# A change to a kernel

A Trainium2 kernel in Tile. Each change is traced through the code before it is run; then its result is given, and at the end why.

## The inputs

From the reference program:

~~~python
kernel_name = 'mk_adaln_attn_ffn_d1_seqx_r4_d3fd16'
~~~

The reference program's inputs, by name, type and shape:

~~~text
x: float32 [4, 512, 512]
fside_BxSxS_0: float32 [4, 512, 512]
cond_512: float32 [4, 128]
L0_cond_w: float32 [512]
L0_cond_u: float32 [512]
L0_attn_W_qkvz: float32 [12288, 512]
L0_attn_W_ba: float32 [64, 512]
L0_attn_conv_w: float32 [8192, 4]
L0_attn_dt_bias: float32 [32]
L0_attn_A_log: float32 [32]
L0_attn_norm_w: float32 [128]
L0_attn_W_out: float32 [512, 4096]
L0_cond2_w: float32 [512]
L0_cond2_u: float32 [512]
L0_ffn_weight: float32 [512, 512]
L0_ffn_bias: float32 [512]
~~~

## The kernel

This version passes the check below. Parts that the changes do not touch are left out, as marked.

~~~python
from contextlib import ExitStack
import concourse.bass as bass
import concourse.tile as tile
from concourse import mybir
from concourse.masks import make_identity
from concourse._compat import with_exitstack
F32 = mybir.dt.float32
I32 = mybir.dt.int32
AF = mybir.ActivationFunctionType
ALU = mybir.AluOpType
AX = mybir.AxisListType
PSUM = bass.MemoryType.PSUM
P = 128
EPS = 1e-6
BS = 32
GROUP = 4
AHEAD = 6
def bc(ap, axis, n):
    ap = ap.unsqueeze(axis)
    shape = list(ap.shape)
    shape[axis] = n
    return ap.to_broadcast(shape)
def backwards(ap):
    (ps, pn), (fs, fn) = ap.ap
    return bass.AP(ap.tensor, ap.offset + fs * (fn - 1), [[ps, pn], [-fs, fn]])
# ... lines 26 to 46 left out
):
    nc = tc.nc
    B, S, D = x.shape
    HV = A_log.shape[0]
    HQ = HV // 2
    HD = norm_w.shape[0]
    KT = D // P
    NC = S // P
    SLAB = 6 * HD
    NT = B * S
    class InOrder:
        def __init__(self, engine):
            self.engine = engine
        def __getattr__(self, name):
            op = getattr(self.engine, name)
            return lambda *args, **kw: tc.keep_in_program_order(op(*args, **kw))
    V, A, G, T, Q = (InOrder(e) for e in (nc.vector, nc.scalar, nc.gpsimd, nc.tensor, nc.sync))
    NB = P // BS
    NM = 2 * NC
    NU = B * HQ
    const = ctx.enter_context(tc.tile_pool(name="const", bufs=1))
    dram = ctx.enter_context(tc.tile_pool(name="dram", bufs=1, space=bass.MemoryType.DRAM))
    pp = ctx.enter_context(tc.tile_pool(name="pp", bufs=1, space=PSUM))
    banks = {"pp": 2, "pj": 3, "inv": 1, "st": 2}
    def bank(tag, name):
        return pp.tile([P, 512], F32, tag=tag, name=name, bufs=banks[tag])
    ident = const.tile([P, P], F32, name="ident")
    make_identity(nc, ident)
    ones = const.tile([P, P], F32, name="ones")
    G.memset(ones, 1.0)
    tri_le = const.tile([P, P], F32, name="tri_le")
# ... lines 78 to 82 left out
    tri_gt = const.tile([P, P], F32, name="tri_gt")
# ... lines 84 to 88 left out
    FAR = 1e30
    inv_t, inv_n = [], []
    for i in range(2):
        t = const.tile([P, NM, P], F32, name=f"inv_t{i}")
        G.memset(t, 0.0)
        inv_t.append(t)
        t = const.tile([2 * BS, NM, 3 * BS], F32, name=f"inv_n{i}")
        G.memset(t, 0.0)
        inv_n.append(t)
    wu = const.tile([P, 4, KT], F32, name="wu")
    for n, v in enumerate((w1, w2, u1, u2)):
        Q.dma_start(out=wu[:, n, :], in_=v.rearrange("(n p) -> p n", p=P))
    alog = const.tile([P, HV], F32, name="alog")
    Q.dma_start(out=alog, in_=A_log.partition_broadcast(P))
    dtb = const.tile([P, HV], F32, name="dtb")
    Q.dma_start(out=dtb, in_=dt_bias.partition_broadcast(P))
    nw = const.tile([P, 1], F32, name="nw")
    Q.dma_start(out=nw, in_=norm_w.rearrange("(p o) -> p o", o=1))
    base2 = dram.tile([B, KT, P, S], F32, name="base2")
    x1 = dram.tile([B, P, NC, D], F32, name="x1")
    wsc = dram.tile([HQ, SLAB // P, P, KT * P], F32, name="wsc")
    wosc = dram.tile([HQ, 2, P, D], F32, name="wosc")
    NG = (NU + GROUP - 1) // GROUP
    gsc = dram.tile([B, HQ, NC * 2 * P], F32, name="gsc")
    blocks_m = dram.tile([NG, GROUP, NB, NM, BS, BS], F32, name="blocks_m")
    blocks_n = dram.tile([NG, GROUP, NB, NM, BS, BS], F32, name="blocks_n")
    blocks_t = dram.tile([NG, GROUP, NB, NM, BS, BS], F32, name="blocks_t")
    with ExitStack() as main:
        bp = main.enter_context(tc.tile_pool(name="bp", bufs=2))
        wkp = main.enter_context(tc.tile_pool(name="wk", bufs=1))
        ld = main.enter_context(tc.tile_pool(name="ld", bufs=4))
        wp = main.enter_context(tc.tile_pool(name="wp", bufs=1))
        kp = main.enter_context(tc.tile_pool(name="kp", bufs=AHEAD + 2))
        mp = main.enter_context(tc.tile_pool(name="mp", bufs=AHEAD + 1))
        sp = main.enter_context(tc.tile_pool(name="sp", bufs=1))
        u1p = main.enter_context(tc.tile_pool(name="u1", bufs=1))
        u2p = main.enter_context(tc.tile_pool(name="u2", bufs=2))
        sm = main.enter_context(tc.tile_pool(name="sm", bufs=4))
        xs, cT, beta, gsum, eg = {}, {}, {}, {}, {}
        units = {}
        def unit(n):
            return (*divmod(n, HQ), units.setdefault(n, {}))
        first_raw = {}
        xs[0] = bp.tile([P, NC, D], F32, tag="x", name="x_0")
        for cb in range(KT):
            at = slice(cb * P, (cb + 1) * P)
            raw = ld.tile([P, NC, P], F32, tag="raw", name=f"raw_k_first_{cb}")
            for t, src in ((raw, fside), (xs[0][:, :, at], x)):
                A.dma_start(out=t, in_=src[0, :, at].rearrange("(c p) d -> p c d", p=P))
            first_raw[cb] = raw
        tf = const.tile([P, B], F32, name="tf")
        with tc.tile_pool(name="tcond", bufs=1) as tp:
            tcond = tp.tile([P, B, cond.shape[1]], F32, name="tcond")
# ... lines 142 to 146 left out
        half_tf = const.tile([P, B], F32, name="half_tf")
        V.tensor_scalar(half_tf, tf, 0.5, 0.5, ALU.mult, ALU.add)
        scale = const.tile([P, B], F32, name="scale")
        V.tensor_scalar(scale, tf, 0.2, 0.8, ALU.mult, ALU.add)
        ew = const.tile([P, 2, KT], F32, name="ew")
        A.activation(ew, wu[:, 0:2, :], AF.Exp)
        A.activation(ew, ew, AF.Exp, scale=-1.0)
        decay = const.tile([P, 2, KT, B], F32, name="decay")
        for n in range(2):
            V.tensor_tensor(decay[:, n], bc(ew[:, n, :], 2, B), bc(half_tf, 1, KT), ALU.mult)
        nea = const.tile([P, HV], F32, name="nea")
        A.activation(nea, alog, AF.Exp)
        V.tensor_scalar_mul(nea, nea, -1.0)
        def load_slice(w):
            b, d = w["b"], slice(w["cb"] * P, (w["cb"] + 1) * P)
            raw = w["raw"] = ld.tile([P, NC, P], F32, tag="raw", name=f"raw_{w['name']}")
            Q.dma_start(out=raw, in_=fside[b, :, d].rearrange("(c p) d -> p c d", p=P))
            if w["n"] == 0 and w["cb"] == 0:
                xs[b] = bp.tile([P, NC, D], F32, tag="x", name=f"x_{b}")
                Q.dma_start(out=xs[b], in_=x[b].rearrange("(c p) d -> p c d", p=P))
        def turn_slice(w, what):
            if what == "x" and w["n"]:
                return
            d = slice(w["cb"] * P, (w["cb"] + 1) * P)
            ps = w["ps_" + what] = bank("pj", f"ps_{what}_{w['name']}")
            for c in range(NC):
                raw = w["raw"][:, c, :] if what == "k" else xs[w["b"]][:, c, d]
                T.transpose(ps[:, c * P : (c + 1) * P], raw, ident)
        def wkv_start(n, b, cb, homes=None):
            w = {"n": n, "b": b, "cb": cb, "name": f"{n}_{b}_{cb}"}
            def tile_of(what):
                pool, tag = (homes or {}).get(what, (wkp, what))
                return pool.tile([P, S], F32, tag=tag, name=f"{what}_{w['name']}")
            w["tile"] = tile_of
            if n == 0 and cb == 0:
                cT[b] = bp.tile([P, KT, S], F32, tag="cT", name=f"cT_{b}")
            return w
        def wkv_copy(w):
            w["k"] = w["tile"]("k")
            A.copy(w["k"], w["ps_k"])
        def wkv_bound(w):
            n, cb, k = w["n"], w["cb"], w["k"]
            w["ek"] = w["tile"]("ek")
            V.tensor_scalar_min(w["ek"], k, 30.0)
            w["d"] = w["tile"]("d")
            V.tensor_scalar(w["d"], k, wu[:, 2 + n, cb : cb + 1], 30.0, ALU.add, ALU.min)
        def wkv_exp(w):
            A.activation(w["ek"], w["ek"], AF.Exp)
            A.activation(w["d"], w["d"], AF.Exp)
        def wkv_x(w):
            if w["n"] == 0:
                b, cb = w["b"], w["cb"]
                A.activation(cT[b][:, cb], w["ps_x"], AF.Exp, scale=-1.0)
        def wkv_mix(w):
            w["ekv"] = w["tile"]("ekv")
            G.tensor_tensor(w["ekv"], w["ek"], w["k"], ALU.mult)
            G.tensor_tensor(w["d"], w["d"], w["ek"], ALU.subtract)
        def wkv_scan(w, what, back):
            n, b, cb = w["n"], w["b"], w["cb"]
            dec = decay[:, n, cb, b : b + 1].to_broadcast([P, S])
            src = w["ek" if what == "d" else "ekv"]
            tag = "b" if back else {"d": "f", "n": "ek"}[what]
            t = w["tile"](tag)
            if back:
                V.tensor_tensor_scan(
                    backwards(t[:, :]), dec, backwards(src[:, :]), 0.0, ALU.mult, ALU.add
                )
            else:
                V.tensor_tensor_scan(t, dec, src, 0.0, ALU.mult, ALU.add)
            w[what + ("b" if back else "f")] = t
        def wkv_sum(w, what):
            f = w[what + "f"]
            G.tensor_tensor(f, f, w[what + "b"], ALU.add)
            if what == "n":
                G.tensor_tensor(w["d"], w["d"], w["k"], ALU.mult)
            G.tensor_tensor(f, f, w["d"], ALU.add)
        def wkv_under(w):
            den = w["df"]
            V.tensor_scalar_max(den, den, 1e-8)
            if w["n"] == 0:
                e = cT[w["b"]][:, w["cb"]]
                V.scalar_tensor_tensor(den, e, 1.0, den, ALU.add, ALU.mult)
        def wkv_over(w):
            V.reciprocal(w["df"], w["df"])
        def wkv_end(w):
            n, b, cb, num = w["n"], w["b"], w["cb"], w["nf"]
            dst = cT[b][:, cb] if n == 0 else num
            V.scalar_tensor_tensor(dst, num, scale[:, b : b + 1], w["df"], ALU.mult, ALU.mult)
            if n == 1:
                Q.dma_start(out=base2[b, cb], in_=num)
        def gates_product(g):
            b = g["b"]
            ps = bank("pj", f"ps_ba_{b}")
            ba = ps[:, : NC * 2 * HV].rearrange("p (c o) -> p c o", c=NC)
            for c in range(NC):
                for k in range(KT):
                    T.matmul(
                        ba[:, c, :], lhsT=cT[b][:, k, c * P : (c + 1) * P],
                        rhs=wbaT[:, k, :], start=(k == 0), stop=(k == KT - 1),
                    )
            g["ba"] = ps[:, : NC * 2 * HV].rearrange("p (c q f r) -> p c q f r", c=NC, f=2, r=2)
        def gates_tile(g, name, tag):
            t = wkp.tile([P, S], F32, tag=tag, name=f"sp_{name}_{g['b']}")
            return t[:, : NC * HV].rearrange("p (c h) -> p c h", c=NC)
        def gates_exp(g):
            b, ba = g["b"], g["ba"]
            beta[b] = bt = bp.tile([P, NC, HV], F32, tag="beta", name=f"beta_{b}")
# ... lines 254 to 281 left out
        def gates_sum(g):
            n = NC * HV
            ps = g["ps"] = bank("pj", f"ps_g_{g['b']}")
            flat = g["y"].rearrange("p c h -> p (c h)")
            for i, lhsT in enumerate((tri_le, tri_gt, ones)):
                T.matmul(ps[:, i * n : (i + 1) * n], lhsT=lhsT, rhs=flat, start=True, stop=True)
        def gates_keep(g):
            b, n, ps = g["b"], NC * HV, g["ps"]
            eg[b] = bp.tile([P, 3, NC, HV], F32, tag="eg", name=f"eg_{b}")
            A.activation(eg[b].rearrange("p a c h -> p (a c h)"), ps[:, : 3 * n], AF.Exp)
            gsum[b] = bp.tile([P, 2, NC, HV], F32, tag="gsum", name=f"gsum_{b}")
# ... lines 293 to 295 left out
            g["flat"] = wkp.tile([P, S], F32, tag="ekv", name=f"sp_f_{b}")
# ... lines 297 to 300 left out
        def gates_turn(g):
            g["pt"] = bank("pj", f"ps_gt_{g['b']}")
            T.transpose(g["pt"][: NC * HV, :P], g["flat"][:, : NC * HV], ident)
        def gates_rows(g):
            b, n = g["b"], NC * HV
            rows = wkp.tile([P, S], F32, tag="d", name=f"sp_r_{b}")
            A.copy(rows[:n, :P], g["pt"][:n, :P])
            Q.dma_start(out=gsc[b].rearrange("q (x t) -> (q x) t", t=P), in_=rows[:n, :P])
        def slab_start(n, r, home=None):
            b, hq, u = unit(n)
            tag, bufs = {0: ("wx", 3), 1: ("wk", 1), 2: ("wx", 3), 3: ("wx", 3)}.get(r, ("wz", 1))
            if home is not None:
                w = home.rearrange("p (k o) -> p k o", k=KT)
            elif r == 5:
                w = u["w4"]
            else:
                w = wp.tile([P, KT, (2 if r == 4 else 1) * P], F32, tag=tag, bufs=bufs, name=f"w_{n}_{r}")
            u[f"w{r}"] = w
            part = u[f"wpart{r}"] = w[:, :, P:] if r == 5 else w[:, :, :P]
            if b:
                Q.dma_start(out=part, in_=wsc[hq, r].rearrange("p (k o) -> p k o", k=KT))
                return
            raw = u[f"wraw{r}"] = ld.tile([P, D], F32, tag="raw", name=f"wraw_{n}_{r}")
            row = hq * SLAB + r * P
            Q.dma_start(out=raw, in_=W_qkvz[row : row + P, :])
        def slab_turn(n, r):
            b, hq, u = unit(n)
            if b == 0:
                ps = u[f"wps{r}"] = bank("pj", f"ps_w_{n}_{r}")
                for k in range(KT):
                    T.transpose(
                        ps[:, k * P : (k + 1) * P], u[f"wraw{r}"][:, k * P : (k + 1) * P], ident
                    )
        def slab_end(n, r):
            b, hq, u = unit(n)
            if b == 0:
                part = u[f"wpart{r}"]
                A.copy(part, u[f"wps{r}"].rearrange("p (k o) -> p k o", k=KT))
                if B > 1:
                    Q.dma_start(out=wsc[hq, r].rearrange("p (k o) -> p k o", k=KT), in_=part)
        def out_start(n, h):
            b, hq, u = unit(n)
            w = u[f"wo{h}"] = wp.tile([P, D], F32, tag="wo", bufs=2, name=f"wo_{n}_{h}")
            if b:
                Q.dma_start(out=w, in_=wosc[hq, h])
                return
            raw = u[f"woraw{h}"] = ld.tile([P, KT, P], F32, tag="raw", name=f"woraw_{n}_{h}")
            f = (2 * hq + h) * HD
            Q.dma_start(out=raw, in_=W_out[:, f : f + HD].rearrange("(n p) f -> p n f", p=P))
        def out_turn(n, h):
            b, hq, u = unit(n)
            if b == 0:
                ps = u[f"wops{h}"] = bank("pj", f"ps_wo_{n}_{h}")
                for k in range(KT):
                    T.transpose(ps[:, k * P : (k + 1) * P], u[f"woraw{h}"][:, k, :], ident)
        def out_end(n, h):
            b, hq, u = unit(n)
            if b == 0:
                A.activation(u[f"wo{h}"], u[f"wops{h}"], AF.Copy, scale=nw)
                if B > 1:
                    Q.dma_start(out=wosc[hq, h], in_=u[f"wo{h}"])
        def project(n, r, half):
            b, hq, u = unit(n)
            if half == 0:
                u[f"pp{r}"] = bank("pp", f"ps_p_{n}_{r}")
            for k in (2 * half, 2 * half + 1):
                T.matmul(
                    u[f"pp{r}"], lhsT=u[f"w{r}"][:, k, :], rhs=cT[b][:, k, :], start=(k == 0),
                    stop=(k == KT - 1),
                )
        def tap(n, r, back):
# ... lines 372 to 374 left out
            if back == 0:
                u[f"y{r}"] = y = u2p.tile([P, S], F32, tag="y", name=f"y_{n}_{r}")
# ... lines 377 to 383 left out
        def taps(n, r):
            for back in (1, 2, 3):
                tap(n, r, back)
        def silu(n, r):
            b, hq, u = unit(n)
            pool, tag = {0: (u2p, "q"), 1: (kp, "k"), 2: (u1p, "v"), 3: (u1p, "v")}[r]
            u[f"x{r}"] = pool.tile([P, S], F32, tag=tag, name=f"{tag}_{n}_{r}")
            A.activation(u[f"x{r}"], u[f"y{r}"], AF.Silu)
        def square(n, r):
            b, hq, u = unit(n)
            sq = u[f"sq{r}"] = u2p.tile([P, S], F32, tag="y", name=f"sq_{n}_{r}")
            A.activation(sq, u[f"x{r}"], AF.Square)
        def norms(n, r):
            b, hq, u = unit(n)
            ps = u[f"psn{r}"] = bank("pj", f"psn_{n}_{r}")
            for c in range(NC):
                T.matmul(
                    ps[c * 32 : (c + 1) * 32, :P], lhsT=ones[:, :32],
                    rhs=u[f"sq{r}"][:, c * P : (c + 1) * P], start=True, stop=True,
                )
        def norms_copy(n, r):
            b, hq, u = unit(n)
            t = u[f"sn{r}"] = sm.tile([P, P], F32, tag="sn", bufs=2, name=f"sn_{n}_{r}")
            A.copy(t, u[f"psn{r}"][:, :P])
        def norms_turn(n, r):
            b, hq, u = unit(n)
            ps = bank("pj", f"pss_{n}_{r}")
            T.transpose(ps[:, :P], u[f"sn{r}"], ident)
            u[f"pss{r}"] = ps[:, : P : P // NC]
        def root_start(v, n, name):
            y = sm.tile([P, n], F32, tag=f"rs_y{n}", name=f"rs_y_{name}")
            t = sm.tile([P, n], F32, tag=f"rs_t{n}", name=f"rs_t_{name}")
            V.tensor_single_scalar(t.bitcast(I32), v.bitcast(I32), 1, ALU.logical_shift_right)
            V.tensor_scalar(
                y.bitcast(I32), t.bitcast(I32), -1.0, float(0x5F3759DF), ALU.mult, ALU.add
            )
            return v, y, t
        def root(v, y, t):
            for _ in range(3):
                G.tensor_tensor(t, y, y, ALU.mult)
                G.tensor_tensor(t, t, v, ALU.mult)
                G.tensor_scalar(t, t, -0.5, 1.5, ALU.mult, ALU.add)
                G.tensor_tensor(y, y, t, ALU.mult)
        def gap_load(n, what):
            b, hq, u = unit(n)
            pool, tag = {"d": (mp, "M"), "t": (u2p, "at")}[what]
            dk = u[what] = pool.tile([P, NM, P], F32, tag=tag, name=f"dk{what}_{n}")
            Q.dma_start(
                out=dk.rearrange("p m t -> p (m t)"), in_=gsc[b, hq].partition_broadcast(P)
            )
        def gap_mask(n, what):
            dk = units[n][what]
            sign = 1 if what == "d" else -1
            G.affine_select(
                out=dk, in_=dk, compare_op=ALU.is_gt if sign > 0 else ALU.is_ge, fill=sign * FAR,
                base=0, pattern=[[0, NM], [-sign, P]], channel_multiplier=sign,
            )
        def gap_exp(n, what, part):
            b, hq, u = unit(n)
            dk = u[what]
            sign = 0 if what == "d" else 1
            for m in range(part * NM // 2, (part + 1) * NM // 2):
                A.activation(
                    dk[:, m, :], dk[:, m, :], AF.Exp, scale=2.0 * sign - 1.0,
                    bias=gsum[b][:, sign, m // 2, 2 * hq + m % 2 : 2 * hq + m % 2 + 1],
                )
        def key_norm(n):
            b, hq, u = unit(n)
            kn = sm.tile([P, NC], F32, tag="kn", name=f"kn_{n}")
            V.tensor_scalar_add(kn, u["pss1"], HD * EPS)
            u["kroot"] = root_start(kn, NC, f"k_{n}")
            u["rk"] = u["kroot"][1]
        def key_root(n):
            root(*units[n]["kroot"])
            key_factors(n)
        def key_factors(n):
            b, hq, u = unit(n)
            hs = slice(2 * hq, 2 * hq + 2)
            rk = u["rk"]
            br = u["br"] = kp.tile([P, NC, 2], F32, tag="br", name=f"br_{n}")
            G.tensor_tensor(br, beta[b][:, :, hs], bc(rk, 2, 2), ALU.mult)
            nbr = u["nbr"] = kp.tile([P, NC, 2], F32, tag="nbr", name=f"nbr_{n}")
            G.tensor_tensor(nbr, br, bc(rk, 2, 2), ALU.mult)
            G.tensor_scalar(nbr, nbr, -1.0, None, ALU.mult)
            nbe = u["nbe"] = kp.tile([P, NC, 2], F32, tag="nbe", name=f"nbe_{n}")
            G.tensor_tensor(nbe, nbr, eg[b][:, 0, :, hs], ALU.mult)
        def key_pairs(n):
            b, hq, u = unit(n)
            ps = u["kk"] = bank("inv", f"ps_kk_{n}").rearrange("p (c t) -> p c t", t=P)
            for c in range(NC):
                k = u["x1"][:, c * P : (c + 1) * P]
                T.matmul(ps[:, c], lhsT=k, rhs=k, start=True, stop=True)
        def key_matrix(n, part):
            b, hq, u = unit(n)
            M = u["d"]
            for c in (2 * part, 2 * part + 1):
                for h in range(2):
                    m = 2 * c + h
                    V.scalar_tensor_tensor(
                        M[:, m, :], u["kk"][:, c, :], u["nbr"][:, c, h : h + 1], M[:, m, :],
                        ALU.mult, ALU.mult,
                    )
        def key_blocks(n):
            M = units[n]["d"]
            g, i = divmod(n, GROUP)
            for d in range(NB):
                at = slice(d * BS, (d + 1) * BS)
                Q.dma_start(
                    out=blocks_m[g, i, d].rearrange("m i j -> i m j"), in_=M[at, :, at]
                )
        ROWS = "u d m i j -> (u d m) (i j)"
        group = {}
        def group_size(g):
            return min(GROUP, NU - g * GROUP) * NB * NM
        def group_load(g):
            size = group_size(g)
            L = group[g] = sp.tile([P, BS, BS], F32, tag="L", name=f"L_{g}")
            Q.dma_start(
                out=L[:size].rearrange("p i j -> p (i j)"), in_=blocks_m[g].rearrange(ROWS)[:size]
            )
        def group_step(g, j, E=G):
            size, L = group_size(g), group[g]
            left = BS - 1 - j
            t = sp.tile([P, BS * BS // 4], F32, tag="t", name=f"t_{g}_{j}")
            t = t[:, : left * j].rearrange("p (i j) -> p i j", j=j)
            E.tensor_tensor(
                t[:size], bc(L[:size, j + 1 :, j], 2, j), bc(L[:size, j, :j], 1, left), ALU.mult
            )
            E.tensor_tensor(L[:size, j + 1 :, :j], L[:size, j + 1 :, :j], t[:size], ALU.add)
            if j == BS - 2:
                E.memset(L.rearrange("p i j -> p (i j)")[:size, :: BS + 1], 1.0)
        def group_end(g):
            size, L = group_size(g), group.pop(g)
            Lt = sp.tile([P, BS, BS], F32, tag="Lt", name=f"Lt_{g}")
            A.copy(Lt[:size], L[:size].rearrange("p i j -> p j i"))
            for there, t in ((blocks_n, L), (blocks_t, Lt)):
                Q.dma_start(
                    out=there[g].rearrange(ROWS)[:size],
                    in_=t[:size].rearrange("p i j -> p (i j)"),
                )
        b0, b1, b2, b3 = (slice(d * BS, (d + 1) * BS) for d in range(NB))
        lo, hi = slice(0, 2 * BS), slice(2 * BS, 4 * BS)
        def inverse_load(n):
            b, hq, u = unit(n)
            Tt, Tn = u["Tt"], u["Tn"] = inv_t[n % 2], inv_n[n % 2]
            g, i = divmod(n, GROUP)
            for d, at in enumerate((b0, b1, b2, b3)):
                Q.dma_start(
                    out=Tt[at, :, at], in_=blocks_t[g, i, d].rearrange("m i j -> i m j")
                )
                if d < 3:
                    Q.dma_start(
                        out=Tn[b1 if d else b0, :, at],
                        in_=blocks_n[g, i, d].rearrange("m i j -> i m j"),
                    )
        def by_matrix(name):
            return bank("inv", name).rearrange("p (m t) -> p m t", m=NM)
        def inverse_1(n):
            b, hq, u = unit(n)
            M, Tt = u["d"], u["Tt"]
            ps = u["i"] = by_matrix(f"ps_i_{n}")
            for m in range(NM):
                for to, up, dn in ((b0, b0, b1), (b1, b2, b3)):
                    T.matmul(
                        ps[to, m, :BS], lhsT=M[dn, m, up], rhs=Tt[dn, m, dn], start=True, stop=True
                    )
        def inverse_1_end(n):
            b, hq, u = unit(n)
            u["nv"] = u1p.tile([2 * BS, NM, BS], F32, tag="nv", name=f"nv_{n}")
            V.tensor_copy(u["nv"], u["i"][lo, :, :BS])
        def inverse_2(n):
            b, hq, u = unit(n)
            Tn, nv = u["Tn"], u["nv"]
            ps = u["i"] = by_matrix(f"ps_j_{n}")
            for m in range(NM):
                for to, at, col in ((b0, b0, b0), (b2, b1, b2)):
                    T.matmul(
                        ps[to, m, :BS], lhsT=Tn[at, m, col], rhs=nv[at, m, :], start=True, stop=True
                    )
                T.matmul(
                    ps[b1, m, :BS], lhsT=nv[b0, m, :], rhs=Tn[b0, m, b0], start=True, stop=True
                )
        def inverse_2_end(n):
            b, hq, u = unit(n)
            Tt, Tn, ps = u["Tt"], u["Tn"], u["i"]
            V.tensor_copy(Tt[b2, :, b3], ps[b2, :, :BS])
            V.tensor_copy(Tn[b1, :, b0], ps[b1, :, :BS])
            V.tensor_copy(Tt[b0, :, b1], ps[b0, :, :BS])
        def inverse_3(n):
            b, hq, u = unit(n)
            ps = u["i"] = by_matrix(f"ps_i4_{n}")
            for m in range(NM):
                T.matmul(
                    ps[lo, m, :], lhsT=u["d"][hi, m, lo], rhs=u["Tt"][hi, m, hi],
                    start=True, stop=True,
                )
        def inverse_3_end(n):
            b, hq, u = unit(n)
            u["nw"] = u1p.tile([2 * BS, NM, 2 * BS], F32, tag="nw", name=f"nw_{n}")
            V.tensor_copy(u["nw"], u["i"][lo])
        def inverse_4(n):
            b, hq, u = unit(n)
            ps = u["i"] = by_matrix(f"ps_j4_{n}")
            for m in range(NM):
                T.matmul(
                    ps[lo, m, :], lhsT=u["Tn"][:, m, lo], rhs=u["nw"][:, m, :], start=True, stop=True
                )
        def inverse_4_end(n):
            b, hq, u = unit(n)
            V.tensor_copy(u["Tt"][lo, :, hi], u["i"][lo])
        def turn(n, r):
            b, hq, u = unit(n)
            ps = u[f"turn{r}"] = bank("pj", f"ps_{'kt' if r == 1 else 'v'}_{n}_{r}")
            for c in range(NC):
                tok = slice(c * P, (c + 1) * P)
                T.transpose(ps[:, tok], u[f"x{r}"][:, tok], ident)
        def turn_end(n, r):
            b, hq, u = unit(n)
            ps = u[f"turn{r}"]
            if r == 1:
                kt = u["kt"] = u1p.tile([P, NC, P], F32, tag="kt", name=f"kt_{n}")
                A.copy(kt.rearrange("p c d -> p (c d)"), ps)
                return
            if r == 2:
                u["vb"] = u2p.tile([P, NC, 2, HD], F32, tag="vb", name=f"vb_{n}")
# ... lines 609 to 613 left out
        def queries(n):
            b, hq, u = unit(n)
            ps = u["kq"] = bank("inv", f"ps_kq_{n}").rearrange("p (c t) -> p c t", t=P)
            for c in range(NC):
                tok = slice(c * P, (c + 1) * P)
                T.matmul(ps[:, c], lhsT=u["x1"][:, tok], rhs=u["x0"][:, tok], start=True, stop=True)
        def queries_end(n, part):
            b, hq, u = unit(n)
            two = u["t"][:, 4 * part : 4 * part + 4].rearrange("p (c h) t -> p c h t", c=2)
            V.tensor_tensor(two, bc(u["kq"][:, 2 * part : 2 * part + 2], 2, 2), two, ALU.mult)
        def query_norm(n):
            b, hq, u = unit(n)
            u["qe"] = sm.tile([P, NC], F32, tag="qe", name=f"qe_{n}")
            V.tensor_scalar(
                u["qe"], u["pss0"], HD * EPS, float(HD) * HD * EPS * EPS, ALU.mult, ALU.add
            )
        def z_product(n, j, half):
            b, hq, u = unit(n)
            if half == 0:
                u[f"z{j}"] = bank("pp", f"ps_z_{n}_{j}")
            c = 2 * j + half
            for k in range(KT):
                T.matmul(
                    u[f"z{j}"][:, half * 2 * HD : (half + 1) * 2 * HD],
                    lhsT=cT[b][:, k, c * P : (c + 1) * P], rhs=u["w4"][:, k, :],
                    start=(k == 0), stop=(k == KT - 1),
                )
        def z_silu(n, j):
            b, hq, u = unit(n)
            if j == 0:
                u["nz"] = u1p.tile([P, NC, 2, HD], F32, tag="nz", name=f"nz_{n}")
            A.activation(
                u["nz"][:, 2 * j : 2 * j + 2].rearrange("p c h d -> p (c h d)"), u[f"z{j}"], AF.Silu
            )
        def factor(n, what, c, h):
            b, hq, _ = unit(n)
            return eg[b][:, what, c, 2 * hq + h : 2 * hq + h + 1]
        def chunk_r(n, c):
            b, hq, u = unit(n)
            tok = slice(c * P, (c + 1) * P)
            ps = u["s"] = bank("st", f"ps_s_{n}_{c}").rearrange("p (n h d) -> p n h d", n=2, h=2)
            for i in (1, 0):
                T.matmul(ps[:, i], lhsT=u[f"x{i}"][:, tok], rhs=u["state"], start=True, stop=True)
        def chunk_r_end(n, c):
            b, hq, u = unit(n)
            u["r"] = u1p.tile([P, 2, HD], F32, tag="r", name=f"r_{n}_{c}")
            for h in range(2):
                V.scalar_tensor_tensor(
                    u["r"][:, h, :], u["s"][:, 1, h, :], u["nbe"][:, c, h : h + 1],
                    u["vb"][:, c, h, :], ALU.mult, ALU.add,
                )
        def chunk_q_end(n, c):
            b, hq, u = unit(n)
            u["qs"] = u1p.tile([P, 2, HD], F32, tag="qs", name=f"qs_{n}_{c}")
            for h in range(2):
                A.activation(
                    u["qs"][:, h, :], u["s"][:, 0, h, :], AF.Copy, scale=factor(n, 0, c, h)
                )
        def chunk_w(n, c):
            b, hq, u = unit(n)
            r = u["r"] if c else u["vb"][:, 0]
            u["pw"] = bank("st", f"ps_w_{n}_{c}").rearrange("p (n d) -> p n d", n=4)
            for h in range(2):
                T.matmul(
                    u["pw"][:, h, :], lhsT=u["Tt"][:, 2 * c + h, :], rhs=r[:, h, :],
                    start=True, stop=True,
                )
        def chunk_w_end(n, c):
            b, hq, u = unit(n)
            if c < NC - 1:
                u["wd"] = u2p.tile([P, 2, HD], F32, tag="wd", name=f"wd_{n}_{c}")
                for h in range(2):
                    A.activation(
                        u["wd"][:, h, :], u["pw"][:, h, :], AF.Copy, scale=factor(n, 1, c, h)
                    )
            u["w"] = u2p.tile([P, 2, HD], F32, tag="w", name=f"w_{n}_{c}")
            A.copy(u["w"], u["pw"][:, 0:2, :])
        def chunk_t(n, c):
            b, hq, u = unit(n)
            if c < NC - 1:
                u["pst"] = bank("st", f"ps_st_{n}_{c}").rearrange("p (n d) -> p n d", n=4)
                T.matmul(
                    u["pst"][:, 0:2, :], lhsT=u["kt"][:, c, :], rhs=u["wd"], start=True, stop=True
                )
            u["po"] = bank("st", f"ps_o_{n}_{c}").rearrange("p (n d) -> p n d", n=4)
            for h in range(2):
                T.matmul(
                    u["po"][:, h, :], lhsT=u["t"][:, 2 * c + h, :], rhs=u["w"][:, h, :],
                    start=True, stop=True,
                )
        def chunk_t_end(n, c):
            b, hq, u = unit(n)
            if c == 0:
                u["o"] = u2p.tile([P, NC, 2, HD], F32, tag="o", name=f"o_{n}")
                u["ms"] = sm.tile([P, NC, 2], F32, tag="ms", name=f"ms_{n}")
            if c < NC - 1:
                new = u2p.tile([P, 2, HD], F32, tag="state", name=f"state_{n}_{c}")
                if c:
                    for h in range(2):
# ... lines 713 to 715 left out
                        )
                else:
                    V.tensor_copy(new, u["pst"][:, 0:2, :])
                u["state"] = new
            if c:
                V.tensor_tensor(u["o"][:, c], u["po"][:, 0:2, :], u["qs"], ALU.add)
            else:
                V.tensor_copy(u["o"][:, c], u["po"][:, 0:2, :])
        def chunk_squares(n, c):
            b, hq, u = unit(n)
            for h in range(2):
                junk = u1p.tile([P, HD], F32, tag="junk", name=f"junk_{n}_{c}_{h}")
                A.activation(
                    junk, u["o"][:, c, h, :], AF.Square, accum_out=u["ms"][:, c, h : h + 1]
                )
        def out_norm(n):
            b, hq, u = unit(n)
            V.scalar_tensor_tensor(u["ms"], u["ms"], 1.0 / HD, bc(u["qe"], 2, 2), ALU.mult, ALU.add)
            u["oroot"] = root_start(u["ms"].rearrange("p c h -> p (c h)"), 2 * NC, f"o_{n}")
        def out_root(n):
            root(*units[n]["oroot"])
        def out_scale(n, h):
            b, hq, u = unit(n)
            f = u["oroot"][1]
            for c in range(NC):
                o = u["o"][:, c, h, :]
                V.scalar_tensor_tensor(
                    o, o, f[:, 2 * c + h : 2 * c + h + 1], u["nz"][:, c, h, :], ALU.mult, ALU.mult
                )
        def head_turn(n, h):
            b, hq, u = unit(n)
            ps = u["ps_h"] = bank("pj", f"ps_h_{n}_{h}")
            for c in range(NC):
                T.transpose(ps[:, c * P : (c + 1) * P], u["o"][:, c, h, :], ident)
        def head_end(n, h):
            b, hq, u = unit(n)
            if h == 0:
                u["hT"] = u1p.tile([P, 2, S], F32, tag="hT", name=f"hT_{n}")
            A.copy(u["hT"][:, h, :], u["ps_h"])
        def out_product(n, c):
            b, hq, u = unit(n)
            ps = u[f"out{c}"] = bank("pj", f"ps_out_{n}_{c}")
            for h in range(2):
                T.matmul(
                    ps, lhsT=u["hT"][:, h, c * P : (c + 1) * P], rhs=u[f"wo{h}"],
                    start=(h == 0), stop=(h == 1),
                )
        def out_add(n, c):
            b, hq, u = unit(n)
            V.tensor_tensor(xs[b][:, c], xs[b][:, c], u[f"out{c}"], ALU.add)
            if c == NC - 1:
                if hq == HQ - 1 and b < B - 1:
                    Q.dma_start(out=x1[b], in_=xs.pop(b))
                del units[n]
        last = {}
        def last_tile(what, shape, home):
            pool, tag = home
            last[what] = pool.tile(shape, F32, tag=tag, name=f"last_{what}")
        def last_start():
            last_tile("bias", [P, D], (kp, "k"))
            Q.dma_start(out=last["bias"], in_=ffn_b.partition_broadcast(P))
            last_tile("w", [P, KT, D], (bp, "cT"))
            last_tile("x", [P, NC, D], (bp, "x"))
        def fw_load(n):
            w = last["fw", n] = ld.tile([P, D], F32, tag="raw", name=f"fw_{n}")
            Q.dma_start(out=w, in_=ffn_w[n * P : (n + 1) * P, :])
        def fw_abs(n):
            ab = last["fa", n] = ld.tile([P, D], F32, tag="raw", name=f"fa_{n}")
            al = last["al", n] = sm.tile([P, 1], F32, tag="al", name=f"al_{n}")
            A.activation(ab, last["fw", n], AF.Abs, accum_out=al)
        def fw_sign(n):
            ab, al, w = last["fa", n], last["al", n], last["fw", n]
            V.tensor_scalar_mul(al, al, 1.0 / D)
            V.tensor_scalar(ab, w, 0.0, 2.0, ALU.is_ge, ALU.mult)
            V.tensor_scalar(ab, ab, -1.0, al, ALU.add, ALU.mult)
            V.tensor_tensor(ab, ab, w, ALU.subtract)
            V.tensor_tensor(ab, ab, w, ALU.add)
        def fw_turn(n):
            ps = last["fps", n] = bank("pj", f"ps_fw_{n}")
            for k in range(KT):
                T.transpose(ps[:, k * P : (k + 1) * P], last["fa", n][:, k * P : (k + 1) * P], ident)
        def fw_end(n):
            A.copy(
                last["w"][:, :, n * P : (n + 1) * P],
                last["fps", n].rearrange("p (k o) -> p k o", k=KT),
            )
        def last_base(b, half, fresh):
            if fresh:
                last_tile(f"c{half}", [P, 2, KT, P], (mp, "M"))
            for i in range(2):
                c = 2 * half + i
                Q.dma_start(
                    out=last[f"c{half}"][:, i],
                    in_=base2[b, :, :, c * P : (c + 1) * P].rearrange("k p t -> p k t"),
                )
        def last_load(b, c):
            Q.dma_start(out=last["x"][:, c], in_=x1[b, :, c])
        def last_x(b, c):
            return (xs[b] if b in xs else last["x"])[:, c]
        def last_turn(b, c):
            ps = last["ps", b, c] = bank("pj", f"ps_lx_{b}_{c}")
            for k in range(KT):
                T.transpose(
                    ps[:, k * P : (k + 1) * P], last_x(b, c)[:, k * P : (k + 1) * P], ident
                )
        def last_sigmoid(b, c):
            t = last["sg", b, c] = ld.tile([P, S], F32, tag="raw", name=f"sg_{b}_{c}")
            A.activation(t, last["ps", b, c], AF.Sigmoid)
        def last_mix(b, c):
            base = last[f"c{c // 2}"][:, c % 2].rearrange("p k t -> p (k t)")
            G.tensor_tensor(base, base, last["sg", b, c], ALU.mult)
            G.tensor_tensor(last_x(b, c), last_x(b, c), last["bias"], ALU.add)
        def last_product(b, c):
            ps = last["ps", b, c] = bank("pj", f"ps_f_{b}_{c}")
            for k in range(KT):
                T.matmul(
                    ps, lhsT=last[f"c{c // 2}"][:, c % 2, k, :], rhs=last["w"][:, k, :],
                    start=(k == 0), stop=(k == KT - 1),
                )
        def last_add(b, c):
            y = last_x(b, c)
            V.tensor_tensor(y, y, last["ps", b, c], ALU.add)
            Q.dma_start(out=out[b, c * P : (c + 1) * P, :], in_=y)
        K, F, C, O, W = AHEAD, 0, -1, -2, -3
        plan = [
# ... lines 841 to 859 left out
            [(chunk_t, C, 1), (inverse_3, F), ("gate", gates_turn), (chunk_t_end, C, 1), (head_end, O, 1), (silu, K, 1),
             ("wkv", wkv_scan, "d", False), (slab_start, F, 0), ("sub", 7, 27)],
            [(project, F, 2, 1), (slab_turn, F, 3), ("gate", gates_rows), (inverse_3_end, F), ("wkv", wkv_scan, "d", True),
             (square, K, 1), (chunk_squares, C, 1), ("sub", 8, 28)],
            [(chunk_r, C, 2), (inverse_4, F), (norms, K, 1), (tap, F, 2, 0), (slab_end, F, 3), (tap, F, 2, 1),
# ... lines 865 to 868 left out
            [(chunk_w, C, 2), (project, F, 3, 1), (chunk_w_end, C, 2), (key_norm, K), (key_root, K),
             (slab_end, F, 0), ("wkv", wkv_scan, "n", True), ("sub", 11, None)],
            [(project, F, 0, 0), (turn, F, 2), (tap, F, 3, 0), (taps, F, 3), ("store",), ("wkv", wkv_sum, "n"), (out_start, O, 0), ("sub", 12, None)],
            [(chunk_t, C, 2), (slab_turn, C, 4), (chunk_t_end, C, 2), (silu, F, 3),
# ... lines 873 to 888 left out
        INVERSE = (
# ... lines 890 to 892 left out
        EXTRA = {
            3: (0, 0), 4: (0, 1), 5: (0, 2), 7: (0, 3), 9: (1, 0), 11: (1, 1), 12: (1, 2), 13: (1, 3),
        }
        GATES = 8
        lent = []
        for pool, tag, count, shape in (
            (mp, "M", AHEAD + 1, [P, NM, P]), (u2p, "at", 2, [P, NM, P]),
            (u2p, "o", 2, [P, NC, 2, HD]), (u2p, "vb", 2, [P, NC, 2, HD]),
        ):
            for i in range(count):
                t = pool.tile(shape, F32, tag=tag, name=f"lent_{tag}_{i}")
                flat = t.rearrange("p m t -> p (m t)" if len(shape) == 3 else "p c h d -> p (c h d)")
                lent += [flat[:, :S], flat[:, S : 2 * S]]
        for tag in ("f", "b"):
            lent.append(wkp.tile([P, S], F32, tag=tag, name=f"lent_{tag}"))
        lent.reverse()
        homes = []
        for pool, tag, shape in ((u1p, "nz", [P, NC, 2, HD]), (u1p, "hT", [P, 2, S])):
            t = pool.tile(shape, F32, tag=tag, name=f"lent_{tag}")
            flat = t.rearrange("p a s -> p (a s)" if len(shape) == 3 else "p c h d -> p (c h d)")
            homes += [flat[:, :S], flat[:, S : 2 * S]]
        for i in range(2):
            homes.append(u2p.tile([P, S], F32, tag="q", name=f"lent_q_{i}"))
        def first_turn(w):
            cb, at = w["cb"], slice(w["cb"] * P, (w["cb"] + 1) * P)
            for what, tag in (("k", "pj"), ("x", "pp")):
                ps = w["ps_" + what] = bank(tag, f"ps_{what}_first_{w['cb']}")
                for c in range(NC):
                    T.transpose(
                        ps[:, c * P : (c + 1) * P],
                        first_raw[cb][:, c] if what == "k" else xs[0][:, c, at], ident,
                    )
        def first_bound(w):
            cb, ps = w["cb"], w["ps_k"]
            for what in ("k", "ek", "d", "ekv", "df", "db", "nb"):
                w[what] = lent.pop()
            w["nf"] = w["ek"]
            V.tensor_scalar_min(w["ek"], ps, 30.0)
            V.tensor_scalar(w["d"], ps, wu[:, 2, cb : cb + 1], 30.0, ALU.add, ALU.min)
            A.copy(w["k"], ps)
        def first_scan(w, what):
            dec = decay[:, 0, w["cb"], 0:1].to_broadcast([P, S])
            src = w["ek" if what == "d" else "ekv"]
            V.tensor_tensor_scan(w[what + "f"], dec, src, 0.0, ALU.mult, ALU.add)
            V.tensor_tensor_scan(
                backwards(w[what + "b"]), dec, backwards(src), 0.0, ALU.mult, ALU.add
            )
        def first_mix(w):
            G.tensor_tensor(w["ekv"], w["ek"], w["k"], ALU.mult)
            G.tensor_tensor(w["d"], w["d"], w["ek"], ALU.subtract)
            G.tensor_tensor(w["k"], w["d"], w["k"], ALU.mult)
        def first_sum(w, what):
            ps = w["sum_" + what] = bank("st", f"ps_{what}_first_{w['cb']}")
            parts = (w["d" if what == "d" else "k"], w[what + "f"], w[what + "b"])
            for i, part in enumerate(parts):
                T.matmul(ps, lhsT=ident, rhs=part, start=(i == 0), stop=(i == 2))
        def first_end(w):
            cb, den = w["cb"], w["df"]
            V.tensor_scalar_max(den, w["sum_d"], 1e-8)
            e = cT[0][:, cb]
            V.scalar_tensor_tensor(den, e, 1.0, den, ALU.add, ALU.mult)
            V.reciprocal(den, den)
            V.scalar_tensor_tensor(e, w["sum_n"], scale[:, 0:1], den, ALU.mult, ALU.mult)
# ... lines 956 to 960 left out
        for cb in range(KT):
            w = wkv_start(0, 0, cb)
            for i, f in enumerate(stages):
                work.append((i + 4 * cb, cb, f, w))
        turned = 0
        for i, (_, cb, f, w) in enumerate(sorted(work, key=lambda s: s[:2])):
            f, *args = f if isinstance(f, tuple) else (f,)
            f(w, *args)
            if i % 6 == 5 and turned < AHEAD:
# ... lines 970 to 981 left out
        wba_raw = ld.tile([2 * HV, D], F32, tag="raw", name="wba_raw")
        Q.dma_start(out=wba_raw, in_=W_ba)
        wbaT = wp.tile([P, KT, 2 * HV], F32, name="wbaT")
        ps = bank("pj", "ps_wba")
# ... lines 986 to 991 left out
        cw = wp.tile([P, 4 * HQ, 4], F32, name="cw")
        Q.dma_start(out=cw, in_=conv_w.rearrange("(n p) k -> p n k", p=P))
        g = {"b": 0}
        def first_key(n):
            project(n, 1, 0)
            project(n, 1, 1)
        def first_conv(n):
            tap(n, 1, 0)
            taps(n, 1)
        kn = kp.tile([P, AHEAD * NC], F32, tag="kn", bufs=1, name="kn_first")
        def first_norm(n):
            silu(n, 1)
            square(n, 1)
            norms(n, 1)
            norms_copy(n, 1)
            norms_turn(n, 1)
            V.tensor_scalar_add(kn[:, n * NC : (n + 1) * NC], units[n]["pss1"], HD * EPS)
# ... lines 1009 to 1046 left out
        def extra(i):
            b, hq = divmod(i, HQ)
            if i not in extras and hq in EXTRA and i < NU:
                n, cb = EXTRA[hq]
                if b + (n == 0) < B:
                    extras[i] = wkv_start(n, b + (n == 0), cb)
            return extras.get(i)
        jobs = {}
        def job(i, slot, f, *args):
            jobs.setdefault((i, slot), []).append((f, args))
        at = NU - AHEAD
        job(at, 0, last_start)
        for n in range(KT):
            i, slot = at + n // 2, 9 * (n % 2)
            job(i - (slot == 0), (slot - 4) % 22, fw_load, n)
            for more, f in ((0, fw_abs), (1, fw_sign), (3, fw_turn), (4, fw_end)):
                job(i, slot + more, f, n)
        for b in range(B - 1):
            i = at + 2 + 2 * b
            for half in range(2):
                job(i - 1, 15 + half, last_base, b, half, b == 0)
# ... lines 1068 to 1076 left out
        def last_step():
            n = NU - 1
            for f, *cs in (
                (out_product, 0), (out_product, 1), (out_add, 0), (out_product, 2), (out_add, 1),
                (last_turn, 0), (last_sigmoid, 0), (out_product, 3), (out_add, 2), (last_turn, 1),
                (last_mix, 0), (last_sigmoid, 1), (last_turn, 2), (out_add, 3), (last_mix, 1),
                (last_sigmoid, 2), (last_product, 0), (last_mix, 2), (last_turn, 3),
                (last_sigmoid, 3), (last_mix, 3), (last_product, 1), (last_add, 0),
                (last_product, 2), (last_add, 1), (last_product, 3), (last_add, 2), (last_add, 3),
            ):
                f(n if f in (out_product, out_add) else B - 1, *cs)
        for i in range(NU - W - 1):
            b, hq = divmod(i, HQ)
# ... lines 1090 to 1131 left out
_INS = [
# ... lines 1133 to 1136 left out
_OUTS = [((4, 512, 512), "float32")]
def kernel(**inputs):
# ... lines 1139 to 1145 left out
    for name in _INS:
        a = _np.ascontiguousarray(inputs[name])
        arrays[f"in_{name}_dram"] = a
        args.append(nc.dram_tensor(f"in_{name}_dram", a.shape, _mybir.dt.from_np(a.dtype), kind="ExternalInput").ap())
    for i, (shape, dtype) in enumerate(_OUTS):
        dt = _mybir.dt.from_np(_np.dtype(dtype))
        args.append(nc.dram_tensor(f"out_{i}_dram", shape, dt, kind="ExternalOutput").ap())
# ... lines 1153 to 1158 left out
~~~

## The check

Each version is built for the chip and then run in the instruction-level simulator with its race detector on. The run must end, and the outputs must be finite and agree with the reference within bounds. A version can fail by a data race, a semaphore race, a deadlock, NaN or inf, wrong values, a read of memory that it has not written, or a refusal by the build. The simulator fills memory that was never written with NaN and refuses most reads of bytes that still belong to an earlier tile. Tile gives a tile its slot at its first write; tiles of one tag take their slots in the order in which the code first writes them, while other ready work may be reordered; a deadlock over slots is found when the kernel is built. The race detector takes semaphore waits and drains, with what follows from them, as order. Queue order serves between TensorE's matmuls and transposes, except in the row-tile case below; on another engine it does not order a compute instruction's write after an earlier compute instruction's read, whatever the distance. It also counts as data races, when nothing orders them, two engines on one PSUM bank and 32-partition quadrant, reads included; two matmuls from different row tiles of one tiling mode into one bank and quadrant; and two Pool instructions in which different Q7 cores both read or both write the same 16 partitions, the cores being counted from each operand's start partition. A wait on an engine's compute instruction covers its earlier compute instructions. Most reads of SBUF or PSUM bytes last written under another tensor's name are refused, padding included.

## Change 1, to the kernel above

~~~diff
--- before.py
+++ after.py
@@ -92,7 +92,7 @@
         t = const.tile([P, NM, P], F32, name=f"inv_t{i}")
         G.memset(t, 0.0)
         inv_t.append(t)
-        t = const.tile([2 * BS, NM, 3 * BS], F32, name=f"inv_n{i}")
+        t = const.tile([P, NM // 2, 3 * BS], F32, name=f"inv_n{i}")
         G.memset(t, 0.0)
         inv_n.append(t)
     wu = const.tile([P, 4, KT], F32, name="wu")
@@ -521,76 +521,88 @@
                     out=there[g].rearrange(ROWS)[:size],
                     in_=t[:size].rearrange("p i j -> p (i j)"),
                 )
-        b0, b1, b2, b3 = (slice(d * BS, (d + 1) * BS) for d in range(NB))
-        lo, hi = slice(0, 2 * BS), slice(2 * BS, 4 * BS)
+        blocks = [slice(d * BS, (d + 1) * BS) for d in range(NB)]
+        b0, b1, b2, b3 = blocks
+        halves = lo, hi = slice(0, 2 * BS), slice(2 * BS, 4 * BS)
+        HM = NM // 2
+        in_turn = [(h * HM + m, h, m) for m in range(HM) for h in range(2)]
         def inverse_load(n):
             b, hq, u = unit(n)
             Tt, Tn = u["Tt"], u["Tn"] = inv_t[n % 2], inv_n[n % 2]
             g, i = divmod(n, GROUP)
-            for d, at in enumerate((b0, b1, b2, b3)):
+            for d, at in enumerate(blocks):
                 Q.dma_start(
                     out=Tt[at, :, at], in_=blocks_t[g, i, d].rearrange("m i j -> i m j")
                 )
                 if d < 3:
-                    Q.dma_start(
-                        out=Tn[b1 if d else b0, :, at],
-                        in_=blocks_n[g, i, d].rearrange("m i j -> i m j"),
-                    )
+                    for h in range(2):
+                        Q.dma_start(
+                            out=Tn[blocks[2 * h + (d > 0)], :, at],
+                            in_=blocks_n[g, i, d, h * HM : (h + 1) * HM].rearrange("m i j -> i m j"),
+                        )
         def by_matrix(name):
             return bank("inv", name).rearrange("p (m t) -> p m t", m=NM)
         def inverse_1(n):
             b, hq, u = unit(n)
             M, Tt = u["d"], u["Tt"]
             ps = u["i"] = by_matrix(f"ps_i_{n}")
-            for m in range(NM):
-                for to, up, dn in ((b0, b0, b1), (b1, b2, b3)):
+            for m, h, mh in in_turn:
+                for up, dn, to in ((b0, b1, 2 * h), (b2, b3, 2 * h + 1)):
                     T.matmul(
-                        ps[to, m, :BS], lhsT=M[dn, m, up], rhs=Tt[dn, m, dn], start=True, stop=True
+                        ps[blocks[to], mh, :BS], lhsT=M[dn, m, up], rhs=Tt[dn, m, dn],
+                        start=True, stop=True,
                     )
         def inverse_1_end(n):
             b, hq, u = unit(n)
-            u["nv"] = u1p.tile([2 * BS, NM, BS], F32, tag="nv", name=f"nv_{n}")
-            V.tensor_copy(u["nv"], u["i"][lo, :, :BS])
+            u["nv"] = u1p.tile([P, HM, BS], F32, tag="nv", name=f"nv_{n}")
+            V.tensor_copy(u["nv"], u["i"][:, :HM, :BS])
         def inverse_2(n):
             b, hq, u = unit(n)
             Tn, nv = u["Tn"], u["nv"]
             ps = u["i"] = by_matrix(f"ps_j_{n}")
-            for m in range(NM):
-                for to, at, col in ((b0, b0, b0), (b2, b1, b2)):
-                    T.matmul(
-                        ps[to, m, :BS], lhsT=Tn[at, m, col], rhs=nv[at, m, :], start=True, stop=True
-                    )
+            for what in range(3):
+                for m, h, mh in in_turn:
+                    at, dn = blocks[2 * h], blocks[2 * h + 1]
+                    if what == 0:
+                        to, lhsT, rhs = ps[at, mh], Tn[at, mh, b0], nv[at, mh, :]
+                    elif what == 1:
+                        to, lhsT, rhs = ps[dn, mh], Tn[dn, mh, b2], nv[dn, mh, :]
+                    else:
+                        to, lhsT, rhs = ps[at, HM + mh], nv[at, mh, :], Tn[at, mh, b0]
+                    T.matmul(to[:, :BS], lhsT=lhsT, rhs=rhs, start=True, stop=True)
+        def inverse_2_end(n):
+            b, hq, u = unit(n)
+            Tt, Tn, ps = u["Tt"], u["Tn"], u["i"]
+            for h in range(2):
+                at, dn, ms = blocks[2 * h], blocks[2 * h + 1], slice(h * HM, (h + 1) * HM)
+                V.tensor_copy(Tt[b2, ms, b3], ps[dn, :HM, :BS])
+                V.tensor_copy(Tn[dn, :, b0], ps[at, HM:, :BS])
+                V.tensor_copy(Tt[b0, ms, b1], ps[at, :HM, :BS])
+        def inverse_3(n):
+            b, hq, u = unit(n)
+            ps = u["i"] = by_matrix(f"ps_i4_{n}")
+            for m, h, mh in in_turn:
                 T.matmul(
-                    ps[b1, m, :BS], lhsT=nv[b0, m, :], rhs=Tn[b0, m, b0], start=True, stop=True
-                )
-        def inverse_2_end(n):
-            b, hq, u = unit(n)
-            Tt, Tn, ps = u["Tt"], u["Tn"], u["i"]
-            V.tensor_copy(Tt[b2, :, b3], ps[b2, :, :BS])
-            V.tensor_copy(Tn[b1, :, b0], ps[b1, :, :BS])
-            V.tensor_copy(Tt[b0, :, b1], ps[b0, :, :BS])
-        def inverse_3(n):
-            b, hq, u = unit(n)
-            ps = u["i"] = by_matrix(f"ps_i4_{n}")
-            for m in range(NM):
+                    ps[halves[h], mh, :], lhsT=u["d"][hi, m, lo], rhs=u["Tt"][hi, m, hi],
+                    start=True, stop=True,
+                )
+        def inverse_3_end(n):
+            b, hq, u = unit(n)
+            u["nw"] = u1p.tile([P, HM, 2 * BS], F32, tag="nw", name=f"nw_{n}")
+            V.tensor_copy(u["nw"], u["i"][:, :HM])
+        def inverse_4(n):
+            b, hq, u = unit(n)
+            ps = u["i"] = by_matrix(f"ps_j4_{n}")
+            for m, h, mh in in_turn:
+                at = halves[h]
                 T.matmul(
-                    ps[lo, m, :], lhsT=u["d"][hi, m, lo], rhs=u["Tt"][hi, m, hi],
+                    ps[at, mh, :], lhsT=u["Tn"][at, mh, lo], rhs=u["nw"][at, mh, :],
                     start=True, stop=True,
                 )
-        def inverse_3_end(n):
-            b, hq, u = unit(n)
-            u["nw"] = u1p.tile([2 * BS, NM, 2 * BS], F32, tag="nw", name=f"nw_{n}")
-            V.tensor_copy(u["nw"], u["i"][lo])
-        def inverse_4(n):
-            b, hq, u = unit(n)
-            ps = u["i"] = by_matrix(f"ps_j4_{n}")
-            for m in range(NM):
-                T.matmul(
-                    ps[lo, m, :], lhsT=u["Tn"][:, m, lo], rhs=u["nw"][:, m, :], start=True, stop=True
-                )
         def inverse_4_end(n):
             b, hq, u = unit(n)
-            V.tensor_copy(u["Tt"][lo, :, hi], u["i"][lo])
+            for h in range(2):
+                V.tensor_copy(u["Tt"][lo, h * HM : (h + 1) * HM, hi], u["i"][halves[h], :HM])
         def turn(n, r):
             b, hq, u = unit(n)
             ps = u[f"turn{r}"] = bank("pj", f"ps_{'kt' if r == 1 else 'v'}_{n}_{r}")
~~~

### Trace

**1. The hunks.**
- Const hunk: `inv_n{i}` goes from `[2 * BS, NM, 3 * BS]` to `[P, NM // 2, 3 * BS]`, that is [64, 8, 96] to [128, 4, 96]. The memset stays.
- Names: adds `blocks`, `halves`, `HM` and `in_turn`. `b0..b3`, `lo` and `hi` keep their values.
- `inverse_load`: each `Tn` load is split in two, by half of the matrices.
- `inverse_1` and `_end`: outputs in four quadrants of the "inv" bank, columns `mh`; `nv` becomes [128, 4, 32].
- `inverse_2` and `_end`: three passes; outputs in quadrants `2h` and `2h+1`, the third pass in columns `HM + mh`; six copies instead of three.
- `inverse_3` and `_end`: outputs in `halves[h]`; `nw` becomes [128, 4, 64].
- `inverse_4` and `_end`: operands and outputs in `halves[h]`; two copies.

**2. Indices.** S is 512 (from `_OUTS`), so NC = 4, NM = 8 and HM = 4. `in_turn` gives (0,0,0), (4,1,0), (1,0,1), (5,1,1), ..., (3,0,3), (7,1,3). So m = 4h + mh, and every m from 0 to 7 occurs once. `by_matrix` gives [128, 8, 64] over one 2 KiB bank, so column indices 0..7 are in bounds.

**3. Who fills Tn?** Per partition it takes 4·96·4 = 1536 bytes, against 3072 before. Row block `2h + (d > 0)`:
- d=0 puts blocks 0 of matrices 4h..4h+3 in rows `blocks[2h]`, columns b0.
- d=1 and d=2 go to rows `blocks[2h+1]`, columns b1 and b2.

The source `blocks_n[g, i, d, 4h:4h+4]` is [4, 32, 32], rearranged to [32, 4, 32]; the destination is [32, 4, 32]. Shapes agree, each DMA takes its partitions from dim 0, and each names every element once. Columns b1 of rows `blocks[2h]` are written by no load and stay zero from `G.memset(t, 0.0)`, which now covers all 128 partitions. That zero is needed in step 7, and nothing overwrites it.

**4. inverse_1.** For (4,1,0): the first matmul writes `ps[b2, 0, :32]` from `M[b1, 4, b0]` and `Tt[b1, 4, b1]`; the second writes `ps[b3, 0, :32]` from rows b3. For (0,0,0): quadrant 0 from rows b1, quadrant 1 from rows b3.

Do two row tiles meet in one quadrant of the bank? Quadrants 0 and 2 receive only row tile 1, quadrants 1 and 3 only row tile 3. The check counts two matmuls from different row tiles of one tiling mode into one bank and quadrant, and the Trainium skill's PSUM page reports that collision as measured; different column tiles may use one bank together. No pair qualifies. Operands start at 32 and 96, outputs at 0/32/64/96, all positions that the tile scheme allows, and lhsT and rhs share their start.

The copy `u["i"][:, :HM, :BS]` reads 128 partitions × 4 × 32. Each of the 16 (quadrant, mh) pieces was written once by the 16 matmuls. Then nv[blocks[2h], mh] holds what old nv[b0, m] held, and nv[blocks[2h+1], mh] what nv[b1, m] held.

**5. inverse_2.**
- Pass 0: `ps[at, mh]` from `Tn[at, mh, b0]` and `nv[at, mh]`, row tile 2h to quadrant 2h.
- Pass 1: `ps[dn, mh]` from `Tn[dn, mh, b2]` and `nv[dn, mh]`, row tile 2h+1 to quadrant 2h+1.
- Pass 2: `ps[at, 4 + mh]` from `nv[at, mh]` as lhsT and `Tn[at, mh, b0]`, row tile 2h to quadrant 2h.

One row tile per quadrant again. Last trip: mh=3, h=1, pass 2 writes `ps[b2, 7, :32]`, in bounds.

`start=True` clears written-bits of the whole bank in that quadrant. Could pass 2 harm pass 0? Only bits are cleared, the data stays, and every group is one matmul, so nothing accumulates.

Against inverse_1 in the same bank: quadrant 2 was written from row tile 1 and now from row tile 2. The tag "inv" has one buffer, so the new tile's first matmul waits for the copy to `nv`, which itself waited for inverse_1's matmuls; later matmuls stand behind that wait. Ordered.

**6. inverse_2_end.** For h=1: `Tt[b2, 4:8, b3]` from `ps[b3, :4, :32]` (pass 1); `Tn[b3, :, b0]` from `ps[b2, 4:, :32]` (pass 2); `Tt[b0, 4:8, b1]` from `ps[b2, :4, :32]` (pass 0). All [32, 4, 32]. Compared with before: Tt[b2, b3] from the (b2, b1, b2) product, Tn's lower-left block from the transposed product, Tt[b0, b1] from the first. Same values under the new layout.

Does each copy have legal operands? One PSUM input, fp32, an SBUF output, 32 partitions beginning on a quadrant. Input and output starts differ in several. The VectorE page models input and output start quadrants separately for holding, and its hang needs two SBUF tensor inputs, which a copy lacks. This closes.

Does a copy write Tn while a matmul still reads it? `Tn[dn, :, b0]` is disjoint from the columns read at `dn` (b2), and Tile's tracked accesses give the waits anyway.

**7. inverse_3 and inverse_4.** inverse_3: `ps[halves[h], mh, :]` from `u["d"][hi, m, lo]` and `Tt[hi, m, hi]`; K=64, M=64, N=64. Both outputs come from row tile 64, to column tiles 0 and 64. The last trip is m=7, mh=3, into partitions 64..127. `nw` copies `u["i"][:, :HM]`, all 64 columns of which were written.

inverse_4: h=0 uses Tn[lo], nw[lo], ps[lo]; h=1 uses Tn[hi], nw[hi], ps[hi]. Each quadrant sees one row tile. `Tn[hi, mh, lo]` is rows b2,b3 by columns 0..63: b2/b0 diagonal block, b2/b1 zero (step 3), b3/b0 from step 6, b3/b1 the d=1 load. That is the lower triangle the old `Tn[:, m, lo]` held.

`inverse_4_end` for h=1 writes `Tt[lo, 4:8, hi]` from `u["i"][hi, :4]`, [64, 4, 64] on both sides. Here 64 partitions starting at 64 go to a start of 0, with one PSUM input, as in step 6.

**8. Slots, waits and space.** `nv` shrinks from 1024 to 512 bytes per partition and `nw` from 2048 to 1024. Their tags keep one buffer and their order of first writes. Bank tiles are requested in the same order. The next tile of "inv" waits for the releases of every copy, so the added copies extend the wait rather than escape it. The persistent `inv_n` alternates by `n % 2`; a reload for n+2 overlaps bytes read for n, which Tile tracks. Much of the schedule (`plan`) and the names in `INVERSE` (lines 890 to 892) are left out; function names and arguments are unchanged.

**9. Do the old names remain whole?** `b0`, `b1`, `b2`, `b3`, `lo` and `hi` are bound by the chained assignment and unpacking. `to` in inverse_1 is an integer indexing `blocks`; in inverse_2 it is an access pattern [32, 64] cut to [32, 32]. Both uses fit their loops.

**10. Weighing.** No fault was found. The riskiest new accesses are the matmuls writing all four quadrants of one bank from several row tiles. They close on `at, dn = blocks[2 * h], blocks[2 * h + 1]` and on `blocks[to]` with `to` of `2 * h` or `2 * h + 1`, which bind one row tile to each quadrant. The forecast is that the version passes; what remains is a builder rule on copies between different start partitions.

Verdict before the run: it passes the check (chance of passing: 90 in 100).

### Result

The version passed the check. It also gave the right result on a Trainium2 chip.

## Why change 1 passed

A near version failed with a data race:

~~~text
PsumBankConflict: PSUM bank conflict (core 0): PE WRITE(ps_j_0_1189) and the earlier PE WRITE(ps_j_0_1189) both use PSUM bank 7, partitions 0-31, and nothing orders them: the earlier instruction is PE instruction #260 and engine PE is only synchronized with PE instructions through #259. PSUM collision: two Tensor Engine matmuls from different row tiles (stationary operands at SBUF partitions 0 and 64, tiling mode 32x32) write the same PSUM bank quadrant (partitions 0-31 and 0-31) without ordering. The PE array runs different row tiles of one tiling mode concurrently; on trn2 this is NRT error 1004 (PSUM_COLLISION) at 4 or more fp32 columns per matmul and silently wrong sums at 1-2 columns.
[cut]
~~~

From that version to this one:

~~~diff
--- before.py
+++ after.py
@@ -565,18 +565,18 @@
                     at, dn = blocks[2 * h], blocks[2 * h + 1]
                     if what == 0:
-                        to, lhsT, rhs = b0, Tn[at, mh, b0], nv[at, mh, :]
+                        to, lhsT, rhs = ps[at, mh], Tn[at, mh, b0], nv[at, mh, :]
                     elif what == 1:
-                        to, lhsT, rhs = b2, Tn[dn, mh, b2], nv[dn, mh, :]
+                        to, lhsT, rhs = ps[dn, mh], Tn[dn, mh, b2], nv[dn, mh, :]
                     else:
-                        to, lhsT, rhs = dn, nv[at, mh, :], Tn[at, mh, b0]
-                    T.matmul(ps[to, m, :BS], lhsT=lhsT, rhs=rhs, start=True, stop=True)
+                        to, lhsT, rhs = ps[at, HM + mh], nv[at, mh, :], Tn[at, mh, b0]
+                    T.matmul(to[:, :BS], lhsT=lhsT, rhs=rhs, start=True, stop=True)
         def inverse_2_end(n):
             b, hq, u = unit(n)
             Tt, Tn, ps = u["Tt"], u["Tn"], u["i"]
-            V.tensor_copy(Tt[b2, :, b3], ps[b2, :, :BS])
             for h in range(2):
-                dn = blocks[2 * h + 1]
-                V.tensor_copy(Tn[dn, :, b0], ps[dn, h * HM : (h + 1) * HM, :BS])
-            V.tensor_copy(Tt[b0, :, b1], ps[b0, :, :BS])
+                at, dn, ms = blocks[2 * h], blocks[2 * h + 1], slice(h * HM, (h + 1) * HM)
+                V.tensor_copy(Tt[b2, ms, b3], ps[dn, :HM, :BS])
+                V.tensor_copy(Tn[dn, :, b0], ps[at, HM:, :BS])
+                V.tensor_copy(Tt[b0, ms, b1], ps[at, :HM, :BS])
         def inverse_3(n):
             b, hq, u = unit(n)
~~~

The place most exposed is `inverse_2`: it multiplies from all four row tiles into one PSUM bank. The passing version sends each product to a quadrant with one source. `ps[at, mh]` and `ps[at, HM + mh]` take operands starting at `at` (0 or 64), and `ps[dn, mh]` takes operands starting at `dn` (32 or 96). The two products that share quadrant `at` come from the same row tile and use columns 0-3 and 4-7.

The near version had `to = b0` for both values of `h`, with `Tn[at, mh, b0]` at partitions 0 and 64. The message names just that: row tiles 0 and 64, partitions 0-31, bank 7, both writing `ps_j_0_1189`. Likely the pair is m=0 and m=4, adjacent in `in_turn`. Their columns differ, but the rule goes by bank and quadrant. Its `to = b2` pass would likewise mix row tiles 32 and 96 (the message as printed does not show that pair). Merging `h` into columns therefore gave way to splitting it by quadrant, and the copies now read `ps[dn, :HM, :BS]`, `ps[at, HM:, :BS]` and `ps[at, :HM, :BS]`.

The rule is in the message and on the Trainium skill's PSUM page, which reports the collision as measured for two TensorE writes from different row tiles of one tiling mode into one bank and quadrant. The chip run also gave the right result.

The trace in hindsight. Step 5 decided it, by listing row tile and quadrant for each of the three passes; steps 4 and 7 do the same for `inverse_1`, `inverse_3` and `inverse_4`. Recounted: 16 matmuls fill the 16 pieces that `nv` copies; `inv_n` goes from 3072 to 1536 bytes per partition, `nv` from 1024 to 512, `nw` from 2048 to 1024; three copies become six. Step 8 leaves the order of calls in `plan` partly open, as many of its lines are left out. The pass settles step 10's remaining doubt, copies whose PSUM and SBUF start partitions differ: the build took them, and the chip result was right.

To carry over. When small matmuls are spread over PSUM quadrants of one bank, list for each matmul the operands' start partition and the output's quadrant, and check that no quadrant gets unordered writes from two row tiles of one tiling mode, even at different columns.
